# Rework of the closing layer-norm: row statistics by squares for every group, normalisation split between the Scalar and Vector engines

A Trainium2 kernel in raw Bass, reviewed for correctness before it was run.

## The reference

~~~python
import numpy as np
import jax
import jax.numpy as jnp
def _softmax(x, axis=-1):
    return jax.nn.softmax(x, axis=axis)
def _gelu(x):
    return jax.nn.gelu(x, approximate=True)
def _silu(x):
    return jax.nn.silu(x)
def _sigmoid(x):
    return jax.nn.sigmoid(x)
def _layernorm(x, axis=-1, eps=1e-5):
    m = jnp.mean(x, axis=axis, keepdims=True)
    v = jnp.var(x, axis=axis, keepdims=True)
    return (x - m) / jnp.sqrt(v + eps)
def _scatter_add(tgt, idx, src, axis=0):
    return tgt.at[idx].add(src)
def _segment_sum(src, seg, n):
    return jax.ops.segment_sum(src, seg, n)
kernel_name = 'mk_adj_resnorm_d2_adj_512_681569'
def setup_inputs(seed: int = 0):
    np.random.seed(seed)
    _w = jnp.asarray
    def _rec_inputs():
        import jax
        import jax.numpy as jnp
        _gk = jax.random.key(seed)
        x = -0.0002928 + 1 * jax.random.normal(jax.random.fold_in(_gk, 1), (4096, 512), jnp.float32)
        _a = jax.random.bernoulli(jax.random.fold_in(_gk, 2), 0.00195312, (4096, 4096))
        _a = jnp.logical_or(_a, jnp.swapaxes(_a, -1, -2))
        _a = jnp.logical_or(_a, jnp.eye(4096, dtype=bool))
        _af = _a.astype(jnp.float32)
        _af = _af * jax.random.uniform(jax.random.fold_in(_gk, 3), (4096, 4096), jnp.float32, 0.05, 5.41998)
        adj = _af
        return x, adj
    x, adj = _rec_inputs()
    def _L0_gnn_setup():
        import jax, jax.numpy as jnp
        import numpy as np
        N = 8192
        D = 512
        key = jax.random.key(seed)
        ks = jax.random.split(key, 6)
        s = 1.0 / np.sqrt(D)
        return {'x': jax.random.normal(ks[0], (N, D), jnp.float32), 'spatial_encoding': jax.random.normal(ks[1], (N, N), jnp.float32), 'edge_encoding': jax.random.normal(ks[2], (N, N), jnp.float32), 'Wq': jax.random.normal(ks[3], (D, D), jnp.float32) * s, 'bq': jnp.zeros((D,), jnp.float32), 'Wk': jax.random.normal(ks[4], (D, D), jnp.float32) * s, 'bk': jnp.zeros((D,), jnp.float32), 'Wv': jax.random.normal(ks[5], (D, D), jnp.float32) * s, 'bv': jnp.zeros((D,), jnp.float32)}
    _L0_gnn_all = _L0_gnn_setup()
    _L0_gnn_in = {k: v for k, v in _L0_gnn_all.items() if k in ('Wq', 'bq', 'Wk', 'bk', 'Wv', 'bv', )}
    del _L0_gnn_all
    def _L1_gnn_setup():
        import jax, jax.numpy as jnp
        import numpy as np
        NEG_INF = -10000000000.0
        LEAKY_ALPHA = 0.2
        key = jax.random.key(seed)
        k1, k2, k3, k4, k5 = jax.random.split(key, 5)
        N, F, H, D = (4096, 512, 8, 64)
        X = jax.random.normal(k1, (N, F), dtype=jnp.float32)
        A = jax.random.randint(k2, (N, N), 0, 2).astype(jnp.float32)
        W = jax.random.normal(k3, (H, F, D), dtype=jnp.float32) * (1.0 / np.sqrt(F))
        b = jnp.zeros((H, D), dtype=jnp.float32)
        a_self = jax.random.normal(k4, (H, D), dtype=jnp.float32) * (1.0 / np.sqrt(D))
        a_neigh = jax.random.normal(k5, (H, D), dtype=jnp.float32) * (1.0 / np.sqrt(D))
        return {'X': X, 'A': A, 'W': W, 'b': b, 'a_self': a_self, 'a_neigh': a_neigh}
    _L1_gnn_all = _L1_gnn_setup()
    _L1_gnn_in = {k: v for k, v in _L1_gnn_all.items() if k in ('W', 'b', 'a_self', 'a_neigh', )}
    del _L1_gnn_all
    return {
        "x": x,
        "adj": adj,
        "L0_gnn_Wq": _L0_gnn_in["Wq"],
        "L0_gnn_bq": _L0_gnn_in["bq"],
        "L0_gnn_Wk": _L0_gnn_in["Wk"],
        "L0_gnn_bk": _L0_gnn_in["bk"],
        "L0_gnn_Wv": _L0_gnn_in["Wv"],
        "L0_gnn_bv": _L0_gnn_in["bv"],
        "L1_gnn_W": _L1_gnn_in["W"],
        "L1_gnn_b": _L1_gnn_in["b"],
        "L1_gnn_a_self": _L1_gnn_in["a_self"],
        "L1_gnn_a_neigh": _L1_gnn_in["a_neigh"],
    }
def reference(x, adj, L0_gnn_Wq, L0_gnn_bq, L0_gnn_Wk, L0_gnn_bk, L0_gnn_Wv, L0_gnn_bv, L1_gnn_W, L1_gnn_b, L1_gnn_a_self, L1_gnn_a_neigh):
    import jax
    import jax.numpy as jnp
    def _L0_gnn_ref(x, spatial_encoding, edge_encoding, Wq, bq, Wk, bk, Wv, bv):
        import jax, jax.numpy as jnp
        import numpy as np
        N = 8192
        D = 512
        q = x @ Wq.T + bq
        k = x @ Wk.T + bk
        v = x @ Wv.T + bv
        scale = 1.0 / jnp.sqrt(jnp.asarray(q.shape[-1], q.dtype))
        a = q @ k.T * scale + spatial_encoding + edge_encoding
        attn = jax.nn.softmax(a, axis=-1)
        return attn @ v
    def _L1_gnn_ref(X, A, W, b, a_self, a_neigh):
        import jax, jax.numpy as jnp
        import numpy as np
        NEG_INF = -10000000000.0
        LEAKY_ALPHA = 0.2
        feats = jnp.einsum('nf,hfd->hnd', X, W)
        e_self = jnp.einsum('hnd,hd->hn', feats, a_self)
        e_neigh = jnp.einsum('hnd,hd->hn', feats, a_neigh)
        dense = e_self[:, :, None] + e_neigh[:, None, :]
        dense = jnp.where(dense >= 0, dense, LEAKY_ALPHA * dense)
        mask = NEG_INF * (1.0 - A)
        dense = dense + mask[None, :, :]
        attn = jax.nn.softmax(dense, axis=-1)
        out = jnp.einsum('hnm,hmd->hnd', attn, feats) + b[:, None, :]
        H, N, D = out.shape
        out = jnp.transpose(out, (1, 0, 2)).reshape(N, H * D)
        return jax.nn.relu(out)
    x = _layernorm(x + _L0_gnn_ref(x, adj, adj, L0_gnn_Wq, L0_gnn_bq, L0_gnn_Wk, L0_gnn_bk, L0_gnn_Wv, L0_gnn_bv), axis=-1)
    x = _layernorm(x + _L1_gnn_ref(x, adj, L1_gnn_W, L1_gnn_b, L1_gnn_a_self, L1_gnn_a_neigh), axis=-1)
    return x
_drawn_inputs = setup_inputs
def setup_inputs(seed=0):
    import zlib
    import numpy as np
    out = dict(_drawn_inputs(seed))
    spreads = {'L0_gnn_bq': (0.0, 0.1),
     'L0_gnn_bk': (0.0, 0.1),
     'L0_gnn_bv': (0.0, 0.1),
     'L1_gnn_b': (0.0, 0.1)}
    factors = {}
    for name, (base, spread) in spreads.items():
        noise = np.random.default_rng([zlib.crc32(name.encode()), seed]).standard_normal(out[name].shape)
        drawn = base * np.exp(spread * noise) if base else spread * noise
        out[name] = jnp.asarray(drawn.astype(out[name].dtype))
    for name, factor in factors.items():
        out[name] = (out[name] * factor).astype(out[name].dtype)
    return out
~~~

## The kernel before

This version passed the check below.

Parts that the change does not touch are left out, as marked.

~~~python
from contextlib import ExitStack
import concourse.bass as bass
from concourse import mybir
ALU = mybir.AluOpType
ACT = mybir.ActivationFunctionType
AX = mybir.AxisListType
F32 = mybir.dt.float32
F16 = mybir.dt.float16
U32 = mybir.dt.uint32
P = 128
LN2 = 0.6931471805599453
def adj_resnorm_kernel(nc, x, x_t, adj, adj_t, wq, bq, wk, wv_t, bv, w1, b1, a_self, a_neigh, out):
    N, D = x.shape
    H, DH = a_self.shape
    NT = N // P
    KC = D // P
    QB = 512
    NB = N // QB
    JB = QB // P
    NC = NB * NT
    LAG = 36
    SLOTS = 38
    SEEN = 2
    NV = 3
    NPF = 2
    PW = 512
    NPC = N // PW
    NSC = 3
    STEPS = NC + LAG
    TAIL = 12
    PV_ALL = NC - TAIL + 1
    LO_FIRST = NC - 32
    W1_STEPS = 2
    assert D == 512 and N % QB == 0 and H * DH == D and NT == 32 and NB == 8
    W_UP = 32.0
    XT_UP = 0.125
    Y_UP = 8.0
    V_UP = 32.0
    X1_UP = 8.0
    B_UP = 16.0
    HALF_P = 7.0 * LN2
    HALF_SCALE = 0.5 / float(D) ** 0.5
    NEG_INF = -1.0e10
    EPS = 1.0e-5
    ctx = ExitStack()
    with ctx:
        def sb(name, shape, dt):
            return ctx.enter_context(nc.sbuf_tensor(name, shape, dt))
        def ps(name, shape):
            return ctx.enter_context(nc.psum_tensor(name, shape, F32))
        def sem(name):
            return ctx.enter_context(nc.semaphore(name))
        def dram(name, shape, dt):
            return nc.dram_tensor(name, shape, dt, kind="Internal").ap()
# ... lines 55 to 122 left out
        O = [ps(f"O{j}", [P, D]) for j in range(JB)]
        S = [ps(f"S{k}", [P, QB]) for k in range(2)]
        X = ps("X", [P, QB])
        BC = ps("BC", [P, QB])
# ... lines 127 to 137 left out
        wqk_in = [sem(f"wqk_in{o}") for o in range(KC)]
        bq_in, wv_in, w1_in, small_in = map(sem, ("bq_in", "wv_in", "w1_in", "small_in"))
        xs_in = [sem("xs_in0"), sem("xs_in1")]
        const_set = sem("const_set")
        w_hi, w_lo, bq_hi, bias_set = map(sem, ("w_hi", "w_lo", "bq_hi", "bias_set"))
        m_ready, m_hi, m_lo, c_ready, csum_set, c_set = map(
            sem, ("m_ready", "m_hi", "m_lo", "c_ready", "csum_set", "c_set"))
        wv_hi, wv_lo, w1_hi, w1_lo, w1_out = map(sem, ("wv_hi", "wv_lo", "w1_hi", "w1_lo", "w1_out"))
        prod_set, u_set, usq_set = map(sem, ("prod_set", "u_set", "usq_set"))
        xt_hi, xt_lo = sem("xt_hi"), sem("xt_lo")
        vp_ready, vf_set, v_hi, v_lo = map(sem, ("vp_ready", "vf_set", "v_hi", "v_lo"))
        v_out = [sem(f"v_out{k}") for k in range(NV)]
        yp_ready, y_hi, y_lo = map(sem, ("yp_ready", "y_hi", "y_lo"))
        y_out = [sem("y_out0"), sem("y_out1")]
        y_in, w1s_in = [sem("y_in0"), sem("y_in1")], sem("w1s_in")
        adj_in = [sem(f"adj_in{k}") for k in range(4)]
        v_in, v_last, lo_last = [sem(f"v_in{k}") for k in range(NV)], sem("v_last"), sem("lo_last")
        piece_in = [sem(f"piece_in{k}") for k in range(NSC)]
        s_done, s_copied, max_done, sub_done, exp_done, hi_done, lo_done, sum_done, pv_done = map(
            sem, ("s_done", "s_copied", "max_done", "sub_done", "exp_done", "hi_done", "lo_done", "sum_done", "pv_done"))
        mxT_done, mcol_set, diag_set, bc_done = map(sem, ("mxT_done", "mcol_set", "diag_set", "bc_done"))
        rs_done, rinv_set, o_done, h_set = map(sem, ("rs_done", "rinv_set", "o_done", "h_set"))
        xr_in = [sem(f"xr_in{j}") for j in range(JB)]
        stats_set, mv_set, ve_set, rstd_set, x1_set = map(
            sem, ("stats_set", "mv_set", "ve_set", "rstd_set", "x1_set"))
        x1_out = [sem(f"x1_out{j}") for j in range(JB)]
        f_out = [sem("f_out0"), sem("f_out1")]
        x1_hi, x1_lo, x1T_done, x1T_set, f_done, f_set = map(
            sem, ("x1_hi", "x1_lo", "x1T_done", "x1T_set", "f_done", "f_set"))
        cand_set, cidx_set, top_set, gidx_set, pickf_set, scan_set = map(
            sem, ("cand_set", "cidx_set", "top_set", "gidx_set", "pickf_set", "scan_set"))
        usum_ready, thr_set, ok_chain, count_ready, flag_set = map(
            sem, ("usum_ready", "thr_set", "ok_chain", "count_ready", "flag_set"))
        NE = NB + 1
        GROUPS = [range(e * JB, (e + 1) * JB) for e in range(NB - 1)] + [range(NT - JB, NT - 2), range(NT - 2, NT)]
        BY_SQUARES = (1, 3, 5)
        TOGETHER = ((0, 1), (2, 3), (4, 5), (6,), (7,), (8,))
        x1r_in = [sem(f"x1r_in{e}") for e in range(NB - 1)]
        got_in = [sem(f"got_in{e}") for e in range(NE)]
        e_neg, e_square, e_sum, e_sd, e_chain, e_rstd, e_out, e_out_last, out_done = map(
            sem, ("e_neg", "e_square", "e_sum", "e_sd", "e_chain", "e_rstd", "e_out", "e_out_last",
                  "out_done"))
        x1r = xT[:, :, :, :].bitcast(F32).rearrange("p a c n -> p (a c n)").rearrange("p (t d) -> p t d", d=D)
        got = ring[:, 0:NT, :]
        end = yb[:, 1].bitcast(F32).rearrange("p a c n -> p (a c n)")
        e_st = end[:, 0:NT * 6].rearrange("p (t s) -> p t s", s=6)
        e_mean = end[:, 256:256 + 2 * NT].rearrange("p (t s) -> p t s", s=2)
        e_s = end[:, 384:384 + NT]
        e_r = end[:, 448:448 + NT]
        e_t = end[:, 512:512 + NT]
        e_nm = end[:, 576:576 + NT]
        e_tot = end[:, 640:640 + NT]
        okw = end[:, 1024:1024 + 8 * NT]
        g_adj, g_z, g_nb = [ring[:, 8 * k:8 * k + 8, :].rearrange("p s n -> p (s n)") for k in range(3)]
        g_enT = ring[0:H, 0:8, :].rearrange("p s n -> p (s n)")
        g_feats = x1r
        g_p = [pf[:, k, :] for k in range(2)]
        g_xT = mx[:, :]
        g_es = sacc[:, 0:NT * H].rearrange("p (t h) -> p t h", h=H)
        g_row = diag[:, 0, 0:DH]
        g_res = xr[:, 0, :]
        g_head = xr[:, 1, :]
        GP = [O[2], O[3]]
        (gx_in, gT_ready, gT_copied, ge_ready, ge_copied, gen_out, gf_in, gnb_in, ga_in, g_mask, g_log, g_z_set,
         g_shift, g_exp, g_tr, g_pc, g_mm, g_o, g_inv, gro_out, gh_in, gh_chain, gh_fin,
         gh_out) = (sem(f"general_{name}") for name in (
             "x1_in", "x1T_ready", "x1T_copied", "e_ready", "e_copied", "e_neigh_out", "feats_in", "neigh_in",
             "adj_in", "mask", "logits", "z", "shift", "exp", "transposed", "p_copied", "multiplied", "out_set",
             "inv", "row_out", "head_in", "chain", "final", "out"))
        def if_general(eng, path, from_one=()):
            eng.wait_ge(flag_set, 1)
            with eng.register("proven") as proven:
                eng.reg_load(proven, flag[0:1, 0:1])
                with eng.If_ne(proven, N):
                    eng.wait_ge(out_done, 16 * NE)
                    for semaphore in from_one:
                        eng.sem_inc(semaphore, 1)
# ... lines 215 to 218 left out
        def block_at(s, offset):
            b, r = divmod(s - offset - (LAG - 32), NT)
            return b - 2 if r == 0 and 0 <= b - 2 < NB - 1 else None
        def pieces_at(s):
            first, last = LAG, NC - 4
            n = last - first
            lo = min(max(s - first, 0), n) * (NT * NPC) // n
            hi = min(max(s + 1 - first, 0), n) * (NT * NPC) // n
            return range(lo, hi)
        @block.sync
        def _(sp):
# ... lines 230 to 279 left out
            for k in range(NV):
                sp.wait_ge(v_out[k], 16 * len(range(k, NT, NV)))
            for e in range(NV):
                load_v(e)
            sp.wait_ge(y_out[1], 16 * (NB // 2))
            sp.dma_start(yb[:, 1].rearrange("p a c n -> p (a c n)"), y_d[1]).then_inc(y_in[1], 16)
            for s in range(STEPS):
# ... lines 287 to 310 left out
                for j in range(JB):
                    b = block_at(s, 2 + 2 * j)
                    if b is not None:
                        t = b * JB + j
                        sp.wait_ge(x1_set, t + 1)
                        sp.dma_start(x1_d[t * P:(t + 1) * P, :], xr[:, j, :]).then_inc(x1_out[j], 16)
                    b = block_at(s, 4 + 2 * j)
                    if b is not None:
                        t = b * JB + j
                        sp.wait_ge(f_set, t + 1)
# ... lines 321 to 324 left out
                e, r = divmod(s - (NC + 2), 4)
                if r == 0 and 0 <= e < NB - 1:
                    sp.wait_ge(s_done, NC)
                    load_x1(e)
            def store_feats(t):
                sp.wait_ge(f_set, t + 1)
                sp.dma_start(f_d[t * P:(t + 1) * P, :], fb[:, t % 2, :]).then_inc(f_out[t % 2], 16)
            def store_x1(t):
                sp.wait_ge(x1_set, t + 1)
                sp.dma_start(x1_d[t * P:(t + 1) * P, :], x1r[:, t, :]).then_inc(x1_out[t % JB], 16)
            J0, J1, J2, J3 = range(NT - JB, NT)
            store_x1(J0)
            store_x1(J1)
            store_feats(J0)
            store_x1(J2)
            store_feats(J1)
            store_x1(J3)
            store_feats(J2)
            store_feats(J3)
            for tiles in GROUPS:
                first, last = tiles[0], tiles[-1] + 1
                sp.wait_ge(e_out, min(last, NT - 1))
                if last == NT:
                    sp.wait_ge(e_out_last, 1)
                sp.dma_start(out[first * P:last * P, :].rearrange("(j p) n -> p j n", p=P),
                             got[:, first:last, :]).then_inc(out_done, 16)
            sp.wait_ge(out_done, 16 * NE)
            for j in range(JB):
                sp.wait_ge(x1_out[j], NB * 16)
            for k in range(2):
                sp.wait_ge(f_out[k], NT // 2 * 16)
            def general():
                with sp.Fori(0, NT) as t:
                    sp.wait_ge(gT_ready, t + 1)
                    sp.dma_start(g_res, x1_d[bass.ds(t * P, P), :]).then_inc(gx_in, 16)
                sp.dma_start(g_feats, f_d.rearrange("(t p) n -> p t n", p=P)).then_inc(gf_in, 16)
                sp.wait_ge(ge_copied, 2 * NT + 1)
                sp.dma_start(en_d, g_enT).then_inc(gen_out, 16)
                sp.wait_ge(gen_out, 16)
                with sp.Fori(0, H) as h:
                    sp.wait_ge(g_z_set, h * NT + 1)
                    sp.dma_start(g_nb, en_d[bass.ds(h, 1), :].broadcast_to([P, N])).then_inc(gnb_in, 16)
                    with sp.Fori(0, NT) as t:
                        sp.wait_ge(g_log, h * NT + t + 1)
                        sp.dma_start(g_adj, adj[bass.ds(t * P, P), :]).then_inc(ga_in, 16)
# ... lines 370 to 381 left out
        def _(pool):
# ... lines 383 to 392 left out
            for q in range(NPC):
                last = pool.memset(offs[:, q, :], float(q * PW))
            last.then_inc(const_set, 1)
            pool.wait_ge(w1_in, 16)
            pool.wait_ge(small_in, 64)
            for k in range(2):
                for kc in range(KC):
                    pool.tensor_tensor(prod[k][:, kc, :], w1f[:, kc, :], ab[k], ALU.mult).then_inc(prod_set, 1)
            def add_adj(c):
                b, k = divmod(c, NT)
# ... lines 403 to 407 left out
            def x1_rstd(t):
                j = t % JB
                pool.wait_ge(mv_set, t + 1)
                pool.tensor_tensor(ve[:, j:j + 1], mv[:, j, 1:2], eps[:, :], ALU.add).then_inc(ve_set, 1)
                pool.wait_ge(ve_set, t + 1)
                pool.tensor_tensor(rstd[:, j:j + 1], ve[:, j:j + 1], mhalf[:, :], ALU.pow).then_inc(rstd_set, 1)
            for s in range(STEPS):
                e = s - LAG + 1
                if 0 <= e < NC:
                    pool.wait_ge(hi_done, e + 1)
                    if e < LO_FIRST:
                        pool.tensor_tensor(ring16[:, e % SLOTS, 1, :], pf[:, e % NPF, :], ring16[:, e % SLOTS, 0, :],
                                           ALU.subtract).then_inc(lo_done, 1)
                    if e % NT == 0:
                        if e >= NT:
                            pool.wait_ge(rs_done, e // NT)
                        pool.tensor_copy(sacc[:, :], pf[:, e % NPF, :]).then_inc(sum_done, 1)
                    else:
                        pool.wait_ge(sum_done, e)
                        pool.tensor_tensor(sacc[:, :], sacc[:, :], pf[:, e % NPF, :], ALU.add).then_inc(sum_done, 1)
                if s < NC:
                    add_adj(s)
# ... lines 430 to 444 left out
            def general():
                with pool.Fori(0, NT) as t:
                    pool.wait_ge(gh_chain, t * 5 + 3)
                    pool.tensor_tensor(ve[:, 0:1], mv[:, 0, 1:2], eps[:, :], ALU.add).then_inc(gh_chain, 1)
                    pool.wait_ge(gh_chain, t * 5 + 4)
                    pool.tensor_tensor(rstd[:, 0:1], ve[:, 0:1], mhalf[:, :], ALU.pow).then_inc(gh_chain, 1)
            if_general(pool, general)
        @block.tensor
        def _(pe):
# ... lines 454 to 517 left out
            def values_to_end(j):
                pe.wait_ge(v_last, 16 * TAIL)
                for e in range(NC - TAIL, NC):
                    pe.wait_ge(lo_last, e - LO_FIRST + 1)
                    for a, m in ((0, 0), (0, 1), (1, 0)):
                        mm = pe.matmul(O[j][:, :], ring16[:, e % SLOTS, a, j * P:(j + 1) * P], values_of(e)[:, m, :],
                                       start=False, stop=(e == NC - 1 and a == 1))
                mm.then_inc(o_done if j < JB - 1 else pv_done, 1)
            def row_sums(b):
                pe.wait_ge(sum_done, (b + 1) * NT)
# ... lines 528 to 545 left out
            def transpose_x1(t):
                pe.wait_ge(x1_lo, t + 1)
                if t % JB == 0:
                    pe.wait_ge(rinv_set, t // JB + 1)
                    if t // JB + 2 <= NB:
                        pe.wait_ge(mcol_set, min(t // JB + 2, NB))
                elif t // JB < NB - 1:
                    pe.wait_ge(f_set, t)
# ... lines 554 to 647 left out
        def _(act):
            def scaled(dst, src, scale):
                return nc.scalar.activation(dst, src, ACT.Copy, scale=scale)
            def x_hi(g):
# ... lines 652 to 665 left out
            for g in range(NB):
# ... lines 667 to 673 left out
                for jc in range(KC):
# ... lines 675 to 682 left out
                    nc.scalar.activation(yb[:, g % 2, 0, jc, :], O[jc][:, :], ACT.Identity, bias=c8[:, jc:jc + 1],
                                         scale=HALF_SCALE * Y_UP / (W_UP * XT_UP)).then_inc(y_hi, 1)
                if g + 2 < NB:
                    x_hi(g + 2)
# ... lines 687 to 691 left out
            for s in range(STEPS):
# ... lines 693 to 710 left out
                for j in range(JB):
                    b = block_at(s, 2 + 2 * j)
                    if b is not None:
                        t = b * JB + j
                        act.wait_ge(x1_set, t + 1)
# ... lines 716 to 718 left out
                    b = block_at(s, 3 + 2 * j)
                    if b is not None:
                        t = b * JB + j
                        act.wait_ge(x1T_done, t + 1)
# ... lines 723 to 726 left out
            def last_x1_hi(t):
                act.wait_ge(x1_set, t + 1)
                if pair_of(t) == 0 or t == NT - 1:
                    act.wait_ge(x1T_done, t if t == NT - JB else t - 1)
                else:
                    act.wait_ge(sum_done, NC)
                    act.wait_ge(lo_last, NC - LO_FIRST)
                scaled(x1h_of[pair_of(t)][:, 0, :], x1r[:, t, :], X1_UP).then_inc(x1_hi, 1)
            def last_x1T(t):
                act.wait_ge(x1T_done, t + 1)
                act.wait_ge(f_done, t if t == NT - JB else t - 1)
                scaled(x1T_of[pair_of(t)].rearrange("p a c n -> p (a c n)"), x1_bank(t).bitcast(F16), 1.0
                       ).then_inc(x1T_set, 1)
            J0, J1, J2, J3 = range(NT - JB, NT)
            last_x1_hi(J0)
            last_x1T(J0)
            last_x1_hi(J1)
            last_x1T(J1)
            last_x1_hi(J2)
            last_x1T(J2)
            last_x1_hi(J3)
            last_x1T(J3)
            def deviation(k):
                first, last = GROUPS[TOGETHER[k][0]][0], GROUPS[TOGETHER[k][-1]][-1] + 1
                act.wait_ge(mv_set, NT + sum(len(GROUPS[e]) for e in range(TOGETHER[k][-1] + 1) if e not in BY_SQUARES))
                act.wait_ge(e_square, sum(JB for e in BY_SQUARES if e <= TOGETHER[k][-1]))
                nc.scalar.activation(e_s[:, first:last], e_mean[:, first:last, 1], ACT.Sqrt, bias=eps[:, :],
                                     scale=1.0).then_inc(e_sd, 1)
            def normalise(k):
                for e in TOGETHER[k]:
                    act.wait_ge(e_rstd, e + 1)
                    for t in GROUPS[e]:
                        if t < NT - 1:
                            nc.scalar.activation(got[:, t, :], got[:, t, :], ACT.Identity, bias=e_nm[:, t:t + 1],
                                                 scale=e_r[:, t:t + 1]).then_inc(e_out, 1)
            for k, groups in enumerate(TOGETHER):
                for e in groups:
                    if e in BY_SQUARES:
                        act.wait_ge(e_neg, BY_SQUARES.index(e) + 1)
                        for t in GROUPS[e]:
                            nc.scalar.activation(O[t % JB][:, :], got[:, t, :], ACT.Square, bias=e_mean[:, t, 0:1],
                                                 scale=1.0 / float(D) ** 0.5, accum_out=e_mean[:, t, 1:2]
                                                 ).then_inc(e_square, 1)
                deviation(k)
                if k >= 1:
                    normalise(k - 1)
            normalise(len(TOGETHER) - 1)
            def general():
                with act.Fori(0, NT) as t:
                    act.wait_ge(gT_ready, t + 2)
                    act.wait_ge(ge_ready, t + 1)
                    scaled(g_xT, X[:, :], 1.0).then_inc(gT_copied, 1)
                with act.Fori(0, H) as h:
                    with act.Fori(0, NT) as t:
                        n = h * NT + t
                        act.wait_ge(g_shift, n + 1)
                        nc.scalar.activation(g_z, g_z, ACT.Exp, bias=shift[:, :], scale=1.0,
                                             accum_out=rsum1[:, :]).then_inc(g_exp, 1)
                        for g in range(NB):
                            act.wait_ge(g_tr, n * NB + (g + 1) + 1)
                            act.wait_ge(g_mm, n * NB + max(g - 1, 0) + 1)
                            scaled(g_p[g % 2], GP[g % 2][:, :], 1.0).then_inc(g_pc, 1)
            if_general(act, general, (gT_copied, g_pc))
        @block.vector
        def _(dve):
            def lo_part(dst, src, scale, hi):
                return dve.scalar_tensor_tensor(out=dst, in0=src, scalar=scale, in1=hi, op0=ALU.mult,
                                                op1=ALU.subtract)
            def wait_apart(semaphore, value):
                dve.wait_ge(semaphore, value)
                dve.nop(nofuse=True)
            def x_lo(g):
                dve.wait_ge(xt_hi, g + 1)
                cols = slice(g * QB, (g + 1) * QB)
                lo_part(xT[:, 1, :, cols], xs[g % 2], XT_UP, xT[:, 0, :, cols]).then_inc(xt_lo, 1)
            for o in range(KC):
# ... lines 803 to 812 left out
            dve.wait_ge(c_ready, 1)
            dve.tensor_reduce(csum[:, :], X[:, 0:2 * KC].rearrange("p (c b) -> p c b", b=2), AX.X, ALU.add
                              ).then_inc(csum_set, 1)
            dve.wait_ge(csum_set, 1)
# ... lines 817 to 819 left out
            def value_rows(kt):
# ... lines 821 to 823 left out
                dve.scalar_tensor_tensor(out=vf[:, kt % 2, :], in0=S[kt % 2][:, :], scalar=V_UP / (W_UP * XT_UP),
                                         in1=bvb[:, :], op0=ALU.mult, op1=ALU.add).then_inc(vf_set, 1)
            def value_lo(kt):
                dve.wait_ge(v_hi, kt + 1)
                dve.tensor_tensor(vring[:, kt % NV, 1, :], vf[:, kt % 2, :], vring[:, kt % NV, 0, :], ALU.subtract
                                  ).then_inc(v_lo, 1)
            dve.wait_ge(small_in, 64)
            dve.tensor_scalar(bvb[:, :], bvb[:, :], V_UP, None, ALU.mult).then_inc(bias_set, 1)
            dve.wait_ge(bias_set, 2)
            for g in range(NB):
# ... lines 834 to 851 left out
                if g in (2, 3):
                    k = g - 2
                    dve.wait_ge(prod_set, (k + 1) * KC)
                    dve.tensor_reduce(u[:, :, k * H:(k + 1) * H], prod[k].rearrange("p c (h d) -> p c h d", h=H),
                                      AX.X, ALU.add).then_inc(u_set, 1)
                if g == 3:
                    dve.wait_ge(u_set, 2)
                    uf = u[:, :, :].rearrange("p c h -> p (c h)")
                    dve.tensor_tensor_reduce(out=usq[:, :], in0=uf, in1=uf, scale=1.0, scalar=0.0, op0=ALU.mult,
                                             op1=ALU.add, accum_out=usum[:, :]).then_inc(usq_set, 1)
            dve.wait_ge(const_set, 4)
            def scan(p):
# ... lines 864 to 869 left out
            def scan_row(t):
# ... lines 871 to 875 left out
                dve.tensor_tensor(gf, cidx[:, :, :].rearrange("p q k -> p (q k)"),
                                  offs[:, :, :].rearrange("p q k -> p (q k)"), ALU.add).then_inc(gidx_set, 1)
                dve.wait_ge(top_set, t + 1)
                dve.wait_ge(gidx_set, t + 1)
                dve.scalar_tensor_tensor(out=gf, in0=cf, scalar=top8[:, 0:1], in1=gf, op0=ALU.is_equal,
                                         op1=ALU.mult, accum_out=pickf[:, :]).then_inc(pickf_set, 1)
                dve.tensor_copy(top2[:, t, :], top8[:, 0:2]).then_inc(scan_set, 1)
                dve.wait_ge(pickf_set, t + 1)
                dve.tensor_scalar(pick[:, t:t + 1], pickf[:, :], float(N - 1), None, ALU.min).then_inc(scan_set, 1)
            def subtract(e):
                if e % NT == 0:
                    dve.wait_ge(bc_done, e // NT + 1)
                slot = ring[:, e % SLOTS, :]
                dve.tensor_tensor(slot, BC[:, :], slot, ALU.subtract).then_inc(sub_done, 1)
            def last_lo(e):
                dve.wait_ge(hi_done, e + 1)
                dve.tensor_tensor(ring16[:, e % SLOTS, 1, :], pf[:, e % NPF, :], ring16[:, e % SLOTS, 0, :],
                                  ALU.subtract).then_inc(lo_last, 1)
            def maximum(c):
                b, k = divmod(c, NT)
# ... lines 896 to 904 left out
            def maxima(b):
# ... lines 906 to 911 left out
                dve.scalar_tensor_tensor(
                    out=diag[:, :, :],
                    in0=mcol[:, :].rearrange("p (j o) -> p j o", o=1).broadcast_to([P, JB, P]), scalar=HALF_P,
                    in1=ident[:, :].rearrange("p (o n) -> p o n", o=1).broadcast_to([P, JB, P]),
                    op0=ALU.subtract, op1=ALU.mult).then_inc(diag_set, 1)
            def evict_row(t):
                b, j = divmod(t, JB)
# ... lines 919 to 925 left out
                else:
                    dve.wait_ge(pv_done, (b + 1) * NT if b < NB - 1 else PV_ALL)
                dve.scalar_tensor_tensor(out=xr[:, j, :], in0=O[j][:, :], scalar=rinv[:, j:j + 1], in1=xr[:, j, :],
                                         op0=ALU.mult, op1=ALU.add).then_inc(h_set, 1)
            def evict(b):
                for j in range(JB):
                    evict_row(b * JB + j)
            def statistics(t):
                j = t % JB
                dve.wait_ge(h_set, t + 1)
                dve.bn_stats(stats[:, j, :], xr[:, j, :]).then_inc(stats_set, 1)
                wait_apart(stats_set, t + 1)
                dve.bn_aggr(mv[:, j, :], stats[:, j, :]).then_inc(mv_set, 1)
            def normalise_x1(t):
                b, j = divmod(t, JB)
# ... lines 941 to 949 left out
            def evict_feats(t):
# ... lines 951 to 953 left out
                dve.scalar_tensor_tensor(out=fb[:, t % 2, :], in0=feats_bank(t), scalar=1.0 / (W_UP * X1_UP), in1=b1b[:, :],
                                         op0=ALU.mult, op1=ALU.add).then_inc(f_set, 1)
            dve.wait_ge(small_in, 64)
            for s in range(STEPS):
# ... lines 958 to 980 left out
                for j in range(JB):
                    b = block_at(s, 4 + 2 * j)
                    if b is not None:
                        evict_feats(b * JB + j)
            J0, J1, J2, J3 = range(NT - JB, NT)
# ... lines 986 to 998 left out
            evict_feats(J3)
            def prove_single():
                t2 = top2[:, :, :].rearrange("p t k -> p (t k)")
                mask, mag = okw[:, 64:128], okw[:, 128:192]
                by_row = mask.rearrange("p (t k) -> p t k", k=2)
                need, gap = okw[:, 192:224], okw[:, 224:256]
                steps = [0]
                def then(ins):
                    steps[0] += 1
                    ins.then_inc(ok_chain, 1)
                    dve.wait_ge(ok_chain, steps[0])
                dve.wait_ge(usum_ready, 1)
                dve.tensor_scalar(thr[:, :], X[:, 0:1], 64.0, 64.0 + 200.0, ALU.mult, ALU.add).then_inc(thr_set, 1)
                dve.wait_ge(thr_set, 1)
                dve.wait_ge(scan_set, 2 * NT)
                then(dve.tensor_scalar(mask, t2, -1.0, 1.0, ALU.mult, ALU.add))
                then(dve.tensor_scalar(mask, mask, NEG_INF, None, ALU.mult))
                then(dve.scalar_tensor_tensor(out=mag, in0=mask, scalar=-1.0, in1=mask, op0=ALU.mult, op1=ALU.max))
                by_row_mag = mag.rearrange("p (t k) -> p t k", k=2)
                then(dve.tensor_tensor(need, by_row_mag[:, :, 0], by_row_mag[:, :, 1], ALU.add))
                then(dve.tensor_scalar(need, need, 2.0 ** -22, thr[:, :], ALU.mult, ALU.add))
                then(dve.tensor_tensor(gap, by_row[:, :, 0], by_row[:, :, 1], ALU.subtract))
                then(dve.tensor_tensor(gap, gap, need, ALU.is_ge))
                then(dve.tensor_reduce(okw[:, 0:1], gap, AX.X, ALU.add))
            def last_rstd(k):
                t = slice(GROUPS[TOGETHER[k][0]][0], GROUPS[TOGETHER[k][-1]][-1] + 1)
                dve.wait_ge(e_sd, k + 1)
                dve.reciprocal(e_r[:, t], e_s[:, t]).then_inc(e_chain, 1)
                dve.wait_ge(e_chain, k * 4 + 1)
                dve.scalar_tensor_tensor(out=e_t[:, t], in0=e_mean[:, t, 1], scalar=EPS, in1=e_r[:, t], op0=ALU.add,
                                         op1=ALU.mult).then_inc(e_chain, 1)
                dve.wait_ge(e_chain, k * 4 + 2)
                dve.scalar_tensor_tensor(out=e_t[:, t], in0=e_t[:, t], scalar=-0.5, in1=e_r[:, t], op0=ALU.mult,
                                         op1=ALU.mult).then_inc(e_chain, 1)
                dve.wait_ge(e_chain, k * 4 + 3)
                dve.scalar_tensor_tensor(out=e_r[:, t], in0=e_t[:, t], scalar=1.5, in1=e_r[:, t], op0=ALU.add,
                                         op1=ALU.mult).then_inc(e_chain, 1)
                dve.wait_ge(e_chain, k * 4 + 4)
                for e in TOGETHER[k]:
                    t = slice(GROUPS[e][0], GROUPS[e][-1] + 1)
                    dve.scalar_tensor_tensor(out=e_nm[:, t], in0=e_mean[:, t, 0],
                                             scalar=float(D) ** 0.5 if e in BY_SQUARES else -1.0, in1=e_r[:, t],
                                             op0=ALU.mult, op1=ALU.mult).then_inc(e_rstd, 1)
            def last_norm():
                for e, tiles in enumerate(GROUPS):
                    first, last = tiles[0], tiles[-1] + 1
                    if e < NB - 1:
                        dve.wait_ge(x1r_in[e], 16)
                    dve.wait_ge(got_in[e], 16 * len(tiles))
                    for t in tiles:
                        dve.scalar_tensor_tensor(out=got[:, t, :], in0=got[:, t, :], scalar=0.0, in1=x1r[:, t, :],
                                                 op0=ALU.max, op1=ALU.add,
                                                 accum_out=e_tot[:, t:t + 1]).then_inc(e_sum, 1)
                    if e in BY_SQUARES:
                        dve.wait_ge(e_sum, last)
                        dve.tensor_scalar(e_mean[:, first:last, 0], e_tot[:, first:last], -1.0 / float(D) ** 1.5, None,
                                          ALU.mult).then_inc(e_neg, 1)
                        continue
                    for k in range(len(TOGETHER)):
                        if TOGETHER[k][-1] == e - 1:
                            last_rstd(k)
                    counted = sum(len(GROUPS[i]) for i in range(e) if i not in BY_SQUARES)
                    for t in tiles:
                        dve.wait_ge(e_sum, t + 1)
                        dve.bn_stats(e_st[:, t, :], got[:, t, :]).then_inc(stats_set, 1)
                    for n, t in enumerate(tiles):
                        dve.wait_ge(stats_set, NT + counted + n + 1)
                        dve.bn_aggr(e_mean[:, t, :], e_st[:, t, :]).then_inc(mv_set, 1)
                last_rstd(len(TOGETHER) - 1)
                dve.tensor_scalar(got[:, NT - 1, :], got[:, NT - 1, :], e_mean[:, NT - 1, 0:1], e_r[:, NT - 1:NT],
                                  ALU.subtract, ALU.mult).then_inc(e_out_last, 1)
            prove_single()
            last_norm()
            dve.wait_ge(count_ready, 1)
            dve.tensor_copy(flag[:, :], X[0:1, 0:1]).then_inc(flag_set, 1)
            def general():
                with dve.Fori(0, NT) as t:
                    dve.wait_ge(ge_ready, t + 2)
                    dve.tensor_copy(g_enT[:, bass.ds(t * P, P)], S[0][0:H, 0:P]).then_inc(ge_copied, 1)
                    dve.tensor_copy(g_es[:, bass.ds(t, 1), :].rearrange("p t h -> p (t h)"), S[1][:, 0:H]
                                    ).then_inc(ge_copied, 1)
                dve.wait_ge(gen_out, 16)
                dve.wait_ge(ge_copied, 2 * NT + 1)
                with dve.Fori(0, H) as h:
                    with dve.Fori(0, NT) as t:
                        n = h * NT + t
                        dve.wait_ge(ga_in, n * 16 + 16)
                        dve.tensor_scalar(g_adj, g_adj, -1.0, 1.0, ALU.mult, ALU.add).then_inc(g_mask, 1)
                        dve.tensor_copy(thr[:, :], g_es[:, bass.ds(t, 1), bass.ds(h, 1)]
                                        .rearrange("p t h -> p (t h)")).then_inc(g_mask, 1)
                        dve.wait_ge(g_mask, n * 3 + 2)
                        dve.tensor_scalar(g_adj, g_adj, NEG_INF, None, ALU.mult).then_inc(g_mask, 1)
                        dve.wait_ge(gnb_in, h * 16 + 16)
                        dve.wait_ge(g_tr, n * NB + 1)
                        dve.tensor_scalar(g_z, g_nb, thr[:, :], None, ALU.add).then_inc(g_z_set, 1)
                        dve.wait_ge(g_z_set, n + 2)
                        dve.scalar_tensor_tensor(out=g_z, in0=g_z, scalar=0.2, in1=g_z, op0=ALU.mult, op1=ALU.max
                                                 ).then_inc(g_inv, 1)
                        dve.wait_ge(g_inv, n * 3 + 1)
                        wait_apart(g_mask, n * 3 + 3)
                        dve.tensor_tensor_reduce(out=g_z, in0=g_z, in1=g_adj, scale=1.0, scalar=-3.0e38, op0=ALU.add,
                                                 op1=ALU.max, accum_out=rmax[:, :]).then_inc(g_log, 1)
                        dve.wait_ge(g_log, n + 2)
                        dve.tensor_scalar(shift[:, :], rmax[:, :], -1.0, None, ALU.mult).then_inc(g_shift, 1)
                        dve.wait_ge(g_exp, n + 1)
                        dve.reciprocal(rinv1[:, :], rsum1[:, :]).then_inc(g_inv, 1)
                        dve.wait_ge(g_inv, n * 3 + 2)
                        dve.wait_ge(g_mm, n * NB + NB + 1)
                        dve.wait_ge(gro_out, n * 16 + 1)
                        dve.tensor_scalar(g_row, O[0][:, 0:DH], rinv1[:, :], None, ALU.mult).then_inc(g_inv, 1)
                        dve.wait_ge(g_inv, n * 3 + 3)
                        dve.nop().then_inc(g_o, 1)
                with dve.Fori(0, NT) as t:
# ... lines 1112 to 1115 left out
                    dve.wait_ge(gh_chain, t * 5 + 1)
                    dve.bn_stats(stats[:, 0, :], g_res).then_inc(gh_chain, 1)
                    wait_apart(gh_chain, t * 5 + 2)
                    dve.bn_aggr(mv[:, 0, :], stats[:, 0, :]).then_inc(gh_chain, 1)
                    dve.wait_ge(gh_chain, t * 5 + 5)
                    dve.tensor_scalar(g_res, g_res, mv[:, 0, 0:1], rstd[:, 0:1], ALU.subtract, ALU.mult
                                      ).then_inc(gh_fin, 1)
            if_general(dve, general, (ge_copied, g_z_set, g_log, g_o))
def kernel(**inputs):
# ... lines 1125 to 1147 left out
    for name, a in laid_out.items():
        arrays[f"in_{name}"] = a
        args.append(nc.dram_tensor(f"in_{name}", a.shape, mybir.dt.from_np(a.dtype), kind="ExternalInput").ap())
    out = nc.dram_tensor("out", x.shape, F32, kind="ExternalOutput").ap()
# ... lines 1152 to 1155 left out
~~~

## The change

The tail of the kernel normalises 32 gathered row tiles and stores them in nine groups. The new version drops the mixture of `bn_stats` groups and squares groups: every group now gets its mean from `e_tot` and its variance from Square activations with `accum_out` on the Scalar engine. Each group has its own reciprocal-square-root chain, one group behind the sums. The Scalar engine normalises the even tiles and the Vector engine the odd ones, so that both engines share the last pass.

~~~diff
--- before.py
+++ after.py
@@ -169,19 +169,16 @@
         usum_ready, thr_set, ok_chain, count_ready, flag_set = map(
             sem, ("usum_ready", "thr_set", "ok_chain", "count_ready", "flag_set"))
         NE = NB + 1
         GROUPS = [range(e * JB, (e + 1) * JB) for e in range(NB - 1)] + [range(NT - JB, NT - 2), range(NT - 2, NT)]
-        BY_SQUARES = (1, 3, 5)
-        TOGETHER = ((0, 1), (2, 3), (4, 5), (6,), (7,), (8,))
         x1r_in = [sem(f"x1r_in{e}") for e in range(NB - 1)]
         got_in = [sem(f"got_in{e}") for e in range(NE)]
-        e_neg, e_square, e_sum, e_sd, e_chain, e_rstd, e_out, e_out_last, out_done = map(
-            sem, ("e_neg", "e_square", "e_sum", "e_sd", "e_chain", "e_rstd", "e_out", "e_out_last",
+        e_neg, e_square, e_sum, e_sd, e_chain, e_rstd, e_out, e_out_odd, out_done = map(
+            sem, ("e_neg", "e_square", "e_sum", "e_sd", "e_chain", "e_rstd", "e_out", "e_out_odd",
                   "out_done"))
         x1r = xT[:, :, :, :].bitcast(F32).rearrange("p a c n -> p (a c n)").rearrange("p (t d) -> p t d", d=D)
         got = ring[:, 0:NT, :]
         end = yb[:, 1].bitcast(F32).rearrange("p a c n -> p (a c n)")
-        e_st = end[:, 0:NT * 6].rearrange("p (t s) -> p t s", s=6)
         e_mean = end[:, 256:256 + 2 * NT].rearrange("p (t s) -> p t s", s=2)
         e_s = end[:, 384:384 + NT]
         e_r = end[:, 448:448 + NT]
         e_t = end[:, 512:512 + NT]
@@ -342,11 +339,10 @@
             store_feats(J2)
             store_feats(J3)
             for tiles in GROUPS:
                 first, last = tiles[0], tiles[-1] + 1
-                sp.wait_ge(e_out, min(last, NT - 1))
-                if last == NT:
-                    sp.wait_ge(e_out_last, 1)
+                sp.wait_ge(e_out, last // 2)
+                sp.wait_ge(e_out_odd, last // 2)
                 sp.dma_start(out[first * P:last * P, :].rearrange("(j p) n -> p j n", p=P),
                              got[:, first:last, :]).then_inc(out_done, 16)
             sp.wait_ge(out_done, 16 * NE)
             for j in range(JB):
@@ -745,33 +741,25 @@
             last_x1_hi(J2)
             last_x1T(J2)
             last_x1_hi(J3)
             last_x1T(J3)
-            def deviation(k):
-                first, last = GROUPS[TOGETHER[k][0]][0], GROUPS[TOGETHER[k][-1]][-1] + 1
-                act.wait_ge(mv_set, NT + sum(len(GROUPS[e]) for e in range(TOGETHER[k][-1] + 1) if e not in BY_SQUARES))
-                act.wait_ge(e_square, sum(JB for e in BY_SQUARES if e <= TOGETHER[k][-1]))
+            def normalise(e):
+                act.wait_ge(e_rstd, e + 1)
+                for t in GROUPS[e][::2]:
+                    nc.scalar.activation(got[:, t, :], got[:, t, :], ACT.Identity, bias=e_nm[:, t:t + 1],
+                                         scale=e_r[:, t:t + 1]).then_inc(e_out, 1)
+            for e, tiles in enumerate(GROUPS):
+                first, last = tiles[0], tiles[-1] + 1
+                act.wait_ge(e_neg, e + 1)
+                for t in tiles:
+                    nc.scalar.activation(O[t % JB][:, :], got[:, t, :], ACT.Square, bias=e_mean[:, t, 0:1],
+                                         scale=1.0 / float(D) ** 0.5, accum_out=e_mean[:, t, 1:2]).then_inc(e_square, 1)
+                act.wait_ge(e_square, last)
                 nc.scalar.activation(e_s[:, first:last], e_mean[:, first:last, 1], ACT.Sqrt, bias=eps[:, :],
                                      scale=1.0).then_inc(e_sd, 1)
-            def normalise(k):
-                for e in TOGETHER[k]:
-                    act.wait_ge(e_rstd, e + 1)
-                    for t in GROUPS[e]:
-                        if t < NT - 1:
-                            nc.scalar.activation(got[:, t, :], got[:, t, :], ACT.Identity, bias=e_nm[:, t:t + 1],
-                                                 scale=e_r[:, t:t + 1]).then_inc(e_out, 1)
-            for k, groups in enumerate(TOGETHER):
-                for e in groups:
-                    if e in BY_SQUARES:
-                        act.wait_ge(e_neg, BY_SQUARES.index(e) + 1)
-                        for t in GROUPS[e]:
-                            nc.scalar.activation(O[t % JB][:, :], got[:, t, :], ACT.Square, bias=e_mean[:, t, 0:1],
-                                                 scale=1.0 / float(D) ** 0.5, accum_out=e_mean[:, t, 1:2]
-                                                 ).then_inc(e_square, 1)
-                deviation(k)
-                if k >= 1:
-                    normalise(k - 1)
-            normalise(len(TOGETHER) - 1)
+                if e >= 1:
+                    normalise(e - 1)
+            normalise(NE - 1)
             def general():
                 with act.Fori(0, NT) as t:
                     act.wait_ge(gT_ready, t + 2)
                     act.wait_ge(ge_ready, t + 1)
@@ -1019,27 +1007,29 @@
                 then(dve.tensor_scalar(need, need, 2.0 ** -22, thr[:, :], ALU.mult, ALU.add))
                 then(dve.tensor_tensor(gap, by_row[:, :, 0], by_row[:, :, 1], ALU.subtract))
                 then(dve.tensor_tensor(gap, gap, need, ALU.is_ge))
                 then(dve.tensor_reduce(okw[:, 0:1], gap, AX.X, ALU.add))
-            def last_rstd(k):
-                t = slice(GROUPS[TOGETHER[k][0]][0], GROUPS[TOGETHER[k][-1]][-1] + 1)
-                dve.wait_ge(e_sd, k + 1)
+            def last_rstd(e):
+                first, last = GROUPS[e][0], GROUPS[e][-1] + 1
+                t = slice(first, last)
+                dve.wait_ge(e_sd, e + 1)
                 dve.reciprocal(e_r[:, t], e_s[:, t]).then_inc(e_chain, 1)
-                dve.wait_ge(e_chain, k * 4 + 1)
+                dve.wait_ge(e_chain, e * 4 + 1)
                 dve.scalar_tensor_tensor(out=e_t[:, t], in0=e_mean[:, t, 1], scalar=EPS, in1=e_r[:, t], op0=ALU.add,
                                          op1=ALU.mult).then_inc(e_chain, 1)
-                dve.wait_ge(e_chain, k * 4 + 2)
+                dve.wait_ge(e_chain, e * 4 + 2)
                 dve.scalar_tensor_tensor(out=e_t[:, t], in0=e_t[:, t], scalar=-0.5, in1=e_r[:, t], op0=ALU.mult,
                                          op1=ALU.mult).then_inc(e_chain, 1)
-                dve.wait_ge(e_chain, k * 4 + 3)
+                dve.wait_ge(e_chain, e * 4 + 3)
                 dve.scalar_tensor_tensor(out=e_r[:, t], in0=e_t[:, t], scalar=1.5, in1=e_r[:, t], op0=ALU.add,
                                          op1=ALU.mult).then_inc(e_chain, 1)
-                dve.wait_ge(e_chain, k * 4 + 4)
-                for e in TOGETHER[k]:
-                    t = slice(GROUPS[e][0], GROUPS[e][-1] + 1)
-                    dve.scalar_tensor_tensor(out=e_nm[:, t], in0=e_mean[:, t, 0],
-                                             scalar=float(D) ** 0.5 if e in BY_SQUARES else -1.0, in1=e_r[:, t],
-                                             op0=ALU.mult, op1=ALU.mult).then_inc(e_rstd, 1)
+                dve.wait_ge(e_chain, e * 4 + 4)
+                dve.scalar_tensor_tensor(out=e_nm[:, t], in0=e_mean[:, t, 0], scalar=float(D) ** 0.5, in1=e_r[:, t],
+                                         op0=ALU.mult, op1=ALU.mult).then_inc(e_rstd, 1)
+                dve.wait_ge(e_rstd, e + 1)
+                for t in range(first + 1, last, 2):
+                    dve.tensor_scalar(got[:, t, :], got[:, t, :], e_r[:, t:t + 1], e_nm[:, t:t + 1], ALU.mult, ALU.add
+                                      ).then_inc(e_out_odd, 1)
             def last_norm():
                 for e, tiles in enumerate(GROUPS):
                     first, last = tiles[0], tiles[-1] + 1
                     if e < NB - 1:
@@ -1048,27 +1038,14 @@
                     for t in tiles:
                         dve.scalar_tensor_tensor(out=got[:, t, :], in0=got[:, t, :], scalar=0.0, in1=x1r[:, t, :],
                                                  op0=ALU.max, op1=ALU.add,
                                                  accum_out=e_tot[:, t:t + 1]).then_inc(e_sum, 1)
-                    if e in BY_SQUARES:
-                        dve.wait_ge(e_sum, last)
-                        dve.tensor_scalar(e_mean[:, first:last, 0], e_tot[:, first:last], -1.0 / float(D) ** 1.5, None,
-                                          ALU.mult).then_inc(e_neg, 1)
-                        continue
-                    for k in range(len(TOGETHER)):
-                        if TOGETHER[k][-1] == e - 1:
-                            last_rstd(k)
-                    counted = sum(len(GROUPS[i]) for i in range(e) if i not in BY_SQUARES)
-                    for t in tiles:
-                        dve.wait_ge(e_sum, t + 1)
-                        dve.bn_stats(e_st[:, t, :], got[:, t, :]).then_inc(stats_set, 1)
-                    for n, t in enumerate(tiles):
-                        dve.wait_ge(stats_set, NT + counted + n + 1)
-                        dve.bn_aggr(e_mean[:, t, :], e_st[:, t, :]).then_inc(mv_set, 1)
-                last_rstd(len(TOGETHER) - 1)
-                dve.tensor_scalar(got[:, NT - 1, :], got[:, NT - 1, :], e_mean[:, NT - 1, 0:1], e_r[:, NT - 1:NT],
-                                  ALU.subtract, ALU.mult).then_inc(e_out_last, 1)
-            prove_single()
+                    dve.wait_ge(e_sum, last)
+                    dve.tensor_scalar(e_mean[:, first:last, 0], e_tot[:, first:last], -1.0 / float(D) ** 1.5, None,
+                                      ALU.mult).then_inc(e_neg, 1)
+                    if e >= 1:
+                        last_rstd(e - 1)
+                last_rstd(NE - 1)
             last_norm()
             dve.wait_ge(count_ready, 1)
             dve.tensor_copy(flag[:, :], X[0:1, 0:1]).then_inc(flag_set, 1)
             def general():
~~~

## The check

The check is the build for the chip, then a run in the instruction-level simulator with its race detector on. The run must end, and the outputs must be finite and agree with the reference within bounds. The ways it can end:

A. it passes
B. a data race: two accesses to the same memory (SBUF, PSUM or DRAM) that nothing orders, a PSUM bank conflict among them
C. a semaphore race: a wait that different increments can meet, or an increment or clear that is not ordered with a wait and can change what the wait sees
D. deadlock or hang: instructions wait on each other for ever, whether the build finds the cycle, the simulator stops, or the run times out
E. NaN or inf turns up in an output or on the way
F. wrong values: finite, but they differ from the reference by more than the check allows
G. a read of memory that was never written or still holds another tile's data, or an access out of bounds
H. the build refuses the kernel: no space, an operand or instruction that the hardware rules do not allow, or a check of the builder such as low-precision accumulation
I. the chip stops the program with an error

## The review, before the run

**Proof and flag path (least trust).** The old Vector stream ran `prove_single()` and then `last_norm()`. The diff removes the line `prove_single()` along with the last lines of the old `last_norm` and adds it nowhere else. The hunk offsets add up (-3, -4, -12, -10), so no hidden hunk restores it. The `def prove_single():` remains, but nothing calls it.

That function holds the only visible increments of `ok_chain` (eight, through `then`) and of `thr_set` (one). It is also the only writer of `okw[:, 0:1]`, the per-partition count of proven rows. After `last_norm()` the Vector engine still executes `dve.wait_ge(count_ready, 1)` and then copies `X[0:1, 0:1]` to `flag`.

The Tensor engine's part is among the omitted lines. `X` holds the summed count, so a matmul over `okw[:, 0:1]` must produce it and raise `count_ready`. The earlier version passed the race detector, so that matmul must have been ordered after the final `tensor_reduce` into `okw`. The direct signal for that is `ok_chain` reaching 8. It must also follow the read of `X[:, 0:1]` that raised `thr_set`.

Now both semaphores stay at 0. PE waits for `ok_chain`, so `count_ready` stays 0. DVE waits for `count_ready`, so `flag_set` stays 0. Every engine that enters `if_general` waits at `eng.wait_ge(flag_set, 1)`. The output DMAs can finish first, since they depend only on `e_out` and `e_out_odd`, but the program cannot end. The Trainium skill's "Debugging Trainium Hangs" page lists an unsatisfiable set of semaphore waits among the causes of kernel-level hangs.

If PE did not wait for `ok_chain`, it would sum old `yb` bytes that `okw` aliases. The flag would then be wrong, or a race would be reported. That is much less likely.

**Pipeline between ACT and DVE: safe.**
- DVE trip e raises `e_neg` to e+1, then `last_rstd(e - 1)` waits `e_sd >= e`.
- ACT raised that `e_sd` in trip e-1, before `normalise(e - 2)`.
- `normalise(e - 2)` needs `e_rstd >= e-1`, which DVE supplied in its own trip e-1. There is no cycle, and the final `last_rstd(NE - 1)` and `normalise(NE - 1)` match.

**Counts: safe.**
- `e_chain` gains four per group against waits of `e * 4 + 1` to `e * 4 + 4`.
- `e_square` gains one per tile, and ACT waits for `last`.
- Groups hold 4 tiles (seven times), 2 and 2. `GROUPS[e][::2]` and `range(first + 1, last, 2)` split each in half. The store's `last // 2` gives 2, 4, ..., 14, 15, 16 on both semaphores, exactly the totals.
- `stats_set` and `mv_set` no longer pass NT. The only visible waits above NT were in the removed code.

**Buffers: safe.**
- Square reads `got` after `e_neg`, which follows `dve.wait_ge(e_sum, last)`.
- The odd tiles are overwritten by DVE only after `e_sd`, which ACT raises after `e_square` reached `last`.
- `e_r` and `e_nm` are complete before use, through `e_chain` and `e_rstd`.
- The Square scratch in `O[t % JB]` now starts at group 0. `got_in[0]` comes from a gather that can fetch any feature row, so it must follow all feature stores and therefore the last PSUM evictions. Reuse of a bank by the next group follows the `e_square` wait.
- `e_st` is removed with all its uses. `e_mean` column 0 is written before Square reads it, and column 1 by `accum_out` before Sqrt.

**Numerics: safe.** The bias is -tot/D^1.5, which is -mean/sqrt(D). Square at scale 1/sqrt(D) therefore sums to the variance. `e_nm` is bias * sqrt(D) * r = -mean * r. ACT's `r*x + nm` and DVE's mult-then-add agree. The Newton step is unchanged.

**Shapes and build.** The new `tensor_scalar` has two fp32 [P, 1] scalars and one SBUF tensor, which is legal.

A 1%, B 2%, C 1%, D 93%, E 1%, F 1%, G 1%, H 0%, I 0%.

Forecast: D

## The result

The version deadlocked.

~~~text
DeadlockException: Deadlock detected!
simulate(): machine quiescent with 10 timeline(s) still parked — deadlock:
  core 0 I-12412: parked on DeviceAcquire { device: Engine { engine: PE, component: WAIT_STAGE }, role: OTHER, parts: DeviceParts { mask: 65535, mode: 0 } }
  core 0 I-12412: parked on SemWait { wait: SyncWait { sync_type: semaphore, id: 204, ant_name: Some("ok_chain"), wait_mode: sem_ge_imm, wait_value: Some(8), wait_reg: None }, receive_overhead_ns: 29 }
  core 0 I-12414: parked on DeviceAcquire { device: Engine { engine: PE, component: WAIT_STAGE }, role: OTHER, parts: DeviceParts { mask: 65535, mode: 0 } }
  core 0 I-1501: parked on SemWait { wait: SyncWait { sync_type: semaphore, id: 206, ant_name: Some("flag_set"), wait_mode: sem_ge_imm, wait_value: Some(1), wait_reg: None }, receive_overhead_ns: 0 }
  core 0 I-15357: parked on SemWait { wait: SyncWait { sync_type: semaphore, id: 206, ant_name: Some("flag_set"), wait_mode: sem_ge_imm, wait_value: Some(1), wait_reg: None }, receive_overhead_ns: 4 }
  core 0 I-19431: parked on SemWait { wait: SyncWait { sync_type: semaphore, id: 205, ant_name: Some("count_ready"), wait_mode: sem_ge_imm, wait_value: Some(1), wait_reg: None }, receive_overhead_ns: 7 }
  core 0 I-19433: parked on DeviceAcquire { device: Engine { engine: DVE, component: WAIT_STAGE }, role: OTHER, parts: DeviceParts { mask: 65535, mode: 0 } }
  core 0 I-3618: parked on SemWait { wait: SyncWait { sync_type: semaphore, id: 206, ant_name: Some("flag_set"), wait_mode: sem_ge_imm, wait_value: Some(1), wait_reg: None }, receive_overhead_ns: 8 }
  The program has branches, so an instruction said to be still to come may never run.
  Core 0: PE is stuck at I-12412 (Matmult, kernel.py:606): ok_chain (Sem204) is 0 and must be >= 8. Nothing found on this core adds to it.
  Core 0: PL is stuck at I-3618 (TensorLoad, kernel.py:207): flag_set (Sem206) is 0 and must be >= 1. DVE I-19431 (TensorCopy, kernel.py:1050) would add 1, but DVE is stuck at it.
  Core 0: ACT is stuck at I-15357 (TensorLoad, kernel.py:207): flag_set (Sem206) is 0 and must be >= 1. DVE I-19431 (TensorCopy, kernel.py:1050) would add 1, but DVE is stuck at it.
  Core 0: SP is stuck at I-1501 (TensorLoad, kernel.py:207): flag_set (Sem206) is 0 and must be >= 1. DVE I-19431 (TensorCopy, kernel.py:1050) would add 1, but DVE is stuck at it.
  Core 0: DVE is stuck at I-19431 (TensorCopy, kernel.py:1050): count_ready (Sem205) is 0 and must be >= 1. PE I-12412 (Matmult, kernel.py:606) would add 1, but PE is stuck at it.
~~~

## The repair

A later version passed the same check. Against the failing version:

~~~diff
--- before.py
+++ after.py
@@ -1039,18 +1039,19 @@
                         dve.scalar_tensor_tensor(out=got[:, t, :], in0=got[:, t, :], scalar=0.0, in1=x1r[:, t, :],
                                                  op0=ALU.max, op1=ALU.add,
                                                  accum_out=e_tot[:, t:t + 1]).then_inc(e_sum, 1)
                     dve.wait_ge(e_sum, last)
                     dve.tensor_scalar(e_mean[:, first:last, 0], e_tot[:, first:last], -1.0 / float(D) ** 1.5, None,
                                       ALU.mult).then_inc(e_neg, 1)
                     if e >= 1:
                         last_rstd(e - 1)
                 last_rstd(NE - 1)
+            prove_single()
             last_norm()
             dve.wait_ge(count_ready, 1)
             dve.tensor_copy(flag[:, :], X[0:1, 0:1]).then_inc(flag_set, 1)
             def general():
                 with dve.Fori(0, NT) as t:
                     dve.wait_ge(ge_ready, t + 2)
                     dve.tensor_copy(g_enT[:, bass.ds(t * P, P)], S[0][0:H, 0:P]).then_inc(ge_copied, 1)
                     dve.tensor_copy(g_es[:, bass.ds(t, 1), :].rearrange("p t h -> p (t h)"), S[1][:, 0:H]
                                     ).then_inc(ge_copied, 1)
~~~

## Why

**The fault.** The change takes the call `prove_single()` out of the Vector engine's stream and puts it nowhere else. In the version before, the stream ran `prove_single()`, then `last_norm()`, then `dve.wait_ge(count_ready, 1)`. In the failing version only `last_norm()` and the wait remain. The `def prove_single():` stays in the file uncalled: Python raises nothing, and none of its instructions are emitted.

That function makes eight calls of `then`: two `tensor_scalar` on `mask`, one for `mag`, two for `need`, two for `gap`, and the `tensor_reduce` into `okw[:, 0:1]`. Each call runs `ins.then_inc(ok_chain, 1)`. Together they bring `ok_chain` to 8, which is the value the Tensor engine waits for.

**How the message comes about.**
- In code order, the eight increments would stand in the Vector stream ahead of `last_norm()` and of `dve.wait_ge(count_ready, 1)`. They no longer exist.
- The Tensor engine reaches its Matmult at kernel.py:606. The tool says "ok_chain (Sem204) is 0 and must be >= 8. Nothing found on this core adds to it."
- That same Matmult would add 1 to `count_ready`. The Vector engine has issued all of `last_norm()` and is stuck at the copy into `flag`, with `count_ready` at 0.
- That copy carries `.then_inc(flag_set, 1)`. The PL (`pool`), ACT and SP streams stand later still in the chain: each is at kernel.py:207, the `reg_load` behind `eng.wait_ge(flag_set, 1)` in `if_general`.

So this is no cycle. It is a chain of five stuck engines whose first link waits for increments that no instruction makes.

**What had already run.** In the SP stream the output stores and `sp.wait_ge(out_done, 16 * NE)` come before the point where SP is stuck. The stores had therefore finished, and the new group pipeline had run through its semaphores. The deadlock lies after the reworked arithmetic, not in it.

**The repair.** The one added line, `prove_single()` before `last_norm()`, is the whole difference. It restores the eight increments, so the Matmult can issue, `count_ready` reaches 1, the flag is copied and the other engines pass `if_general`. It also restores the write of `okw[:, 0:1]`, the per-partition result of the proof.

It is a cure and does not merely silence the check. Dropping the Tensor engine's wait on `ok_chain` instead could at best let the run proceed without the proof having been computed (not run).

Nothing else in the new tail was altered: the squares for every group, the split into even and odd tiles, the counts of `e_out` and `e_out_odd`. The later version passed with all of it, so none of it belongs to the fault.

**Not settled.** The tool names the Tensor engine's instruction only as a Matmult at kernel.py:606; its operands are not stated, and that it sums `okw[:, 0:1]` is inferred from the names and the flow. Whether that engine also needs `thr_set`, which `prove_single` alone is seen to raise, is not shown. Whether the call could also stand after `last_norm()`, still ahead of the `count_ready` wait, is not run.

## On a chip

The program would hang on a chip as well: no instruction found on the core adds to `ok_chain`, so unless that semaphore held a stale value the Tensor engine's wait could never be met and every other engine would stay behind it. The Trainium skill's "Debugging Trainium Hangs" page lists unsatisfiable semaphore waits as a cause of kernel hangs and says such an execute ends in `NRT_TIMEOUT` or status 1204. No chip run is shown.

## The review in hindsight

The review was right in both letter and cause. The step that decided it was seeing `prove_single()` among the removed lines of the last hunk, and finding no added line that calls it. It also compared the starts of the hunks to rule out a call restored elsewhere.

It then asked what the lost function produced: eight increments of `ok_chain`, one of `thr_set`, and `okw[:, 0:1]`. From the fact that the earlier version passed the race detector it inferred that the Tensor engine must be ordered after the last reduce, most directly by `ok_chain` at 8. The tool confirmed that exact value. The chain it gave, from `ok_chain` to `count_ready` to `flag_set`, is the chain in the report, and its remark that the output stores can finish first fits the place where SP is stuck.

The new pipeline between the Scalar and Vector engines, which it counted and called safe, ran through and later passed. There is no real flaw to name.

## What to carry to other kernels

When an edit replaces the end of a function, list every removed line that is a call and check whether the call survives, and whether it stands on the right engine and ahead of what depends on it. A helper function that is defined and never called emits nothing, and here the build did not complain. For each lost call, add up the semaphore increments it made and find the waits that need them, on every engine. One missing source can stop all engines although the newly written code is correct.
